# A change to a kernel

A Trainium2 kernel in raw Bass. Each change is traced through the code before it is run; then its result is given, and at the end why.

## The inputs

From the reference program:

~~~python
kernel_name = 'mk_xattn_ffn_d1_seqx_r4_ae4b90'
~~~

The reference program's inputs, by name, type and shape:

~~~text
x: float32 [4, 512, 512]
ctx_512: float32 [4, 512, 128]
L0_xattn_W0: float32 [8, 128, 64]
L0_xattn_a_self0: float32 [8, 64]
L0_xattn_a_neigh0: float32 [8, 64]
L0_xattn_b0: float32 [8, 64]
L0_xattn_W1: float32 [8, 512, 64]
L0_xattn_a_self1: float32 [8, 64]
L0_xattn_a_neigh1: float32 [8, 64]
L0_xattn_b1: float32 [8, 64]
L0_ffn_W1: float32 [2048, 512]
L0_ffn_W2: float32 [512, 2048]
~~~

## The kernel

This version passes the check below. Parts that the changes do not touch are left out, as marked.

~~~python
import concourse.bass as bass
from concourse import mybir
from contextlib import ExitStack
FP32 = mybir.dt.float32
FP16 = mybir.dt.float16
BF16 = mybir.dt.bfloat16
ALU = mybir.AluOpType
ACT = mybir.ActivationFunctionType
AX = mybir.AxisListType
P = 128
G, N, F_IN = 4, 512, 128
H, F_OUT = 8, 64
D = H * F_OUT
FF = 2048
RT = N // P
NT = G * RT
KD = D // P
KF = FF // P
FC = FF // D
HK = KF // 2
# ... lines 21 to 25 left out
ROUND16 = 1536.0
class Chain:
    def __init__(self, eng, sem, base=0):
        self.eng, self.sem, self.base, self.n = eng, sem, base, 0
# ... lines 30 to 32 left out
    def add(self, ins):
        self.n += 1
        ins.then_inc(self.sem, 1)
def general_attention(nc, A, x2, ident, sb, pb, sem):
# ... lines 37 to 40 left out
    hT = sb("gp_hT", [P, KD, N], FP32)
    W = [sb("gp_gat_w0", [P, 1, D], FP32), sb("gp_gat_w1", [P, KD, D], FP32)]
# ... lines 43 to 69 left out
    const_in, x_in, t_out, t_in = sem("g_const_in"), sem("g_x_in"), sem("g_t_out"), sem("g_t_in")
    chain, v_ready, var_ready, rstd_ready, mask_ready = (sem(s) for s in (
        "g_chain", "g_v_ready", "g_var_ready", "g_rstd_ready", "g_mask_ready"))
# ... lines 73 to 80 left out
    with nc.Block() as block:
# ... lines 82 to 106 left out
        def _(pe):
# ... lines 108 to 110 left out
            with pe.Fori(0, G) as g:
                pe.wait_ge(x_in, 32 * g + 32)
                for l in range(2):
                    XT = ctxT if l == 0 else hT
# ... lines 115 to 274 left out
def feed_forward(nc, A, x2, wq, wdeq, ident16, sb, pb, sem):
# ... lines 276 to 292 left out
    hid = sb("gp_hidden", [P, 2, FF], FP32)
    ham = sb("gp_h_absmax", [P, 2, 4], FP32)
# ... lines 295 to 298 left out
    ps_1 = [pb(f"gp_ps_1_{i}", [P, D], FP32) for i in range(2)]
    ps_h = [pb(f"gp_ps_h_{i}", [P, HK * P], FP16) for i in range(2)]
    ps_2 = pb("gp_ps_2", [P, D], FP32)
    half_set, chain, xvar, xrstd, xq, xdq_ready = (sem(s) for s in (
        "f_half_set", "f_chain", "f_xvar", "f_xrstd", "f_xq", "f_xdq"))
    xT, xqT_ready, f1, silu, hq, hT, hqT_a, hqT_b, f2, outr = (sem(s) for s in (
        "f_xT", "f_xqT", "f_f1", "f_silu", "f_hq", "f_hT", "f_hqT_a", "f_hqT_b", "f_f2", "f_out"))
    stored = [sem(f"f_stored{i}") for i in range(2)]
    with nc.Block() as block:
# ... lines 308 to 323 left out
        def _(pe):
# ... lines 325 to 336 left out
            def hidden(n, j, first=False):
                pe.wait_ge(xqT_ready, n + 1)
                for c in range(FC):
                    if not (first and c < 2):
                        pe.wait_ge(silu, FC * n + c - 1)
                    for kc in range(KD):
                        last = nc.tensor.matmul(ps_1[c % 2][:], xqT[:, j, kc, :], w1q[:, kc, c * D:(c + 1) * D],
                                                start=(kc == 0), stop=(kc == KD - 1))
                    last.then_inc(f1, 1)
            def project(n, j, first=False):
# ... lines 347 to 349 left out
                for c in range(HK):
                    last = nc.tensor.transpose(ps_h[0][:, c * P:(c + 1) * P], h16[:, j, c * P:(c + 1) * P], ident16[:])
# ... lines 352 to 354 left out
                for c in range(HK):
                    last = nc.tensor.transpose(ps_h[1][:, c * P:(c + 1) * P],
# ... lines 357 to 361 left out
                for kc in range(KF):
                    if kc == HK:
                        pe.wait_ge(hqT_b, n + 1)
                    last = nc.tensor.matmul(ps_2[:], hqT[:, j, kc, :], w2q[:, kc, :],
# ... lines 366 to 388 left out
        def _(act):
# ... lines 390 to 404 left out
            def copy_hT(n, j):
                act.wait_ge(hT, 2 * n + 1)
                if not (isinstance(n, int) and n < 2):
                    act.wait_ge(f2, n - 1)
                nc.scalar.activation(hqT[:, j, 0:HK].rearrange("p c n -> p (c n)"), ps_h[0][:], ACT.Copy,
                                     bias=-ROUND16).then_inc(hqT_a, 1)
# ... lines 411 to 431 left out
        def _(dve):
            def dequant_x():
                nc.vector.tensor_scalar(xdq[:], xan[:], wdeq[:, 0:1], None, ALU.mult).then_inc(xdq_ready, 1)
            PER_X, PER_T = RT * 4 + 1 + 4, 4
            def prepare_x(g, link):
# ... lines 437 to 449 left out
                for t in range(RT):
                    link.add(nc.vector.tensor_reduce(xam[:, t:t + 1], xc[:, t, :], AX.X, ALU.max,
                                                     apply_absolute_value=True))
# ... lines 453 to 461 left out
                for t in range(RT):
                    qv = q16[:, g % 2, t, :] if isinstance(g, int) else \
                        q16[:, bass.ds(g % 2, 1), t, :].rearrange("p o d -> p (o d)")
                    last = nc.vector.tensor_scalar(qv, xc[:, t, :], xA[:, t:t + 1], ROUND16, ALU.mult, ALU.add)
                last.then_inc(xq, 1)
            def round_h(n, j, link, first=False):
                dve.wait_ge(silu, FC * (n + 1))
                link(nc.vector.tensor_reduce(ham[:, j, 0:1], hid[:, j, :], AX.X, ALU.max, apply_absolute_value=True))
                link(nc.vector.tensor_scalar(ham[:, j, 1:2], ham[:, j, 0:1], QMIN_SCALE, 1.0 / QMAX, ALU.max, ALU.mult))
                link(nc.vector.reciprocal(ham[:, j, 2:3], ham[:, j, 1:2]))
                link(nc.vector.tensor_scalar(ham[:, j, 3:4], ham[:, j, 1:2], wdeq[:, 1:2], None, ALU.mult))
                if not first:
                    dve.wait_ge(hT, 2 * (n - 1))
                nc.vector.tensor_scalar(h16[:, j, :], hid[:, j, :], ham[:, j, 2:3], ROUND16,
                                        ALU.mult, ALU.add).then_inc(hq, 1)
            def copy_hT(n, j, first=False):
                dve.wait_ge(hT, 2 * n + 2)
                if not first:
                    dve.wait_ge(f2, n - 1)
                nc.vector.tensor_scalar(hqT[:, j, HK:KF].rearrange("p c n -> p (c n)"), ps_h[1][:], -ROUND16, None,
                                        ALU.add).then_inc(hqT_b, 1)
            def result(n, j, first=False):
                dve.wait_ge(f2, n + 1)
                if not first:
                    dve.wait_ge(stored[j], 8 * (n - j))
                xv = x2[:, n, :] if isinstance(n, int) else x2[:, bass.ds(n, 1), :].rearrange("p o d -> p (o d)")
                nc.vector.scalar_tensor_tensor(out=res[:, j, :], in0=ps_2[:], scalar=ham[:, j, 3:4], in1=xv,
                                               op0=ALU.mult, op1=ALU.add).then_inc(outr, 1)
# ... lines 490 to 501 left out
            per_g, base = RT * PER_T + PER_X, link.n
# ... lines 503 to 521 left out
def wait(eng, sem, value):
    if not isinstance(value, int) or value > 0:
        eng.wait_ge(sem, value)
# ... lines 525 to 528 left out
def one_neighbour(nc, A, wq, wdeq, ident, ident16, verdict, sb, pb, sem):
    NS = 6
    PC = FF
    X = sb("x_all", [P, NT, D], FP32)
    raw = sb("w_raw", [P, NS, PC], FP32)
    slot = [[0, 1, 2, 3], [4, 5, 0, 1]]
    w16 = sb("w_rounded", [P, 2, PC], FP16)
# ... lines 536 to 538 left out
    ones = sb("ones", [P, P], FP32)
    w0 = sb("w0", [P, D], FP32)
    w1 = sb("w1", [P, KD, D], FP32)
    b0T = sb("b0T", [P, KD], FP32)
# ... lines 543 to 547 left out
    idx = sb("idx", [P, NT, 1], mybir.dt.uint32)
    idx2 = sb("idx2", [P, NT, 1], mybir.dt.uint32)
    cg = sb("ctx_gathered", [P, RT, F_IN], FP32)
    yT = sb("yT", [P, N], FP32)
    E = sb("elu_exp", [P, 2, D], FP32)
    hT = sb("hT", [P, KD, N], FP32)
    gb = sb("gat_out", [P, 2, D], FP32)
    junk = sb("squares", [P, D], FP32)
# ... lines 556 to 566 left out
    nhalf = sb("neg_half", [P, 2], FP32)
    phalf = sb("half", [P, 64], FP32)
    rest = sb("wait_carrier", [P, 1], FP32)
# ... lines 570 to 575 stand in the diff
    b1h = h16[0:96, 0, 0:2 * D].bitcast(BF16).rearrange("p (k d) -> p k d", k=2)
    hqT = sb("hqT", [P, 2, KF, P], BF16)
    res = sb("result", [P, 2, D], FP32)
    norms = sb("norms", [P, 10], FP32)
    rown = sb("ctx_norms", [P, NT], FP32)
# ... lines 581 to 586 stand in the diff
    slack = sb("slack", [P, 1], FP32)
    a_row, b0_row = raw[0:1, 4, :], raw[0:1, 5, 0:D]
    ps_x = pb("ps_x", [P, D], FP16)
    ps_1 = [pb(f"ps_1_{i}", [P, D], FP32) for i in range(2)]
    ps_h = [pb(f"ps_h_{i}", [P, HK * P], FP16) for i in range(2)]
    ps_2 = pb("ps_2", [P, D], FP32)
    ps_g = [pb(f"ps_g{i}", [P, D], FP32) for i in range(2)]
    idx_dram = nc.dram_tensor("idx_scratch", [NT * P, 1], mybir.dt.uint32)
    idx_v = idx_dram.ap().rearrange("(g p t) o -> p g (t o)", g=G, t=RT)
    ctx_rows = A["ctx"].rearrange("g n f -> (g n) f")
    x_v = A["x"].rearrange("g (p t) d -> p g (t d)", t=RT)
    out_v = A["out"].rearrange("g (p t) d -> p g (t d)", t=RT)
    ff_v = [A["ff1"].rearrange("(c p) f -> p c f", p=P), A["ff2"].rearrange("(c p) d -> p c d", p=P)]
# ... lines 600 to 616 stand in the diff
            def load_x(g):
                sp.dma_start(X[:, g * RT:(g + 1) * RT, :].rearrange("p t d -> p (t d)"), x_v[:, g, :]).then_inc(x_in[g], 16)
            def load_piece(i, c):
                dst, src = raw[:, slot[i][c], :], ff_v[i]
                n = KD if i == 0 else KF
                src = src[:, c * n // KD:(c + 1) * n // KD, :].rearrange("p c f -> p (c f)") if i == 0 else \
                    src[:, c * n // KD:(c + 1) * n // KD, :]
                if i:
                    dst = dst.rearrange("p (c f) -> p c f", f=D)
                sp.dma_start(dst, src).then_inc(ff_in[i][c], 16)
            load_x(0)
            sp.dma_start(w0[:], A["w0"]).then_inc(w0_in, 16)
# ... lines 629 to 644 stand in the diff
            sp.wait_ge(rounded, KD + 2)
            sp.dma_start(a_row, A["a_flat"]).then_inc(row_in, 16)
            sp.dma_start(b0_row, A["b0row"]).then_inc(row_in, 16)
            with sp.Fori(0, G) as g:
                for t in range(RT):
                    j = t % 2
                    sp.wait_ge(outr, RT * g + t + 1)
                    sp.dma_start(out_v[:, bass.ds(g, 1), t * D:(t + 1) * D], res[:, j:j + 1, :]).then_inc(stored[j], 16)
            for j in range(2):
                sp.wait_ge(stored[j], 16 * (NT // 2))
        @block.gpsimd
        def _(pool):
            for n, i in enumerate((ident, ident16)):
                nc.gpsimd.memset(i[:], 0.0).then_inc(id_set, 1)
                pool.wait_ge(id_set, 2 * n + 1)
# ... lines 660 to 681 stand in the diff
            def add_x(n, j):
                pool.wait_ge(g1_done, n + 1)
                x = at(X, n)
                nc.gpsimd.tensor_tensor(x, x, gb[:, j, :], ALU.add).then_inc(x2_done, 1)
            def root(m):
                pool.wait_ge(xvar, m + 1)
                nc.gpsimd.tensor_tensor(xrs[:], xve[:], nhalf[:], ALU.pow).then_inc(xrstd, 1)
            second_places(0)
# ... lines 690 to 705 stand in the diff
            nc.gpsimd.tensor_tensor(rms[:], rms[:], phalf[:, 0:NT], ALU.pow).then_inc(pow2_out, 1)
        @block.tensor
        def _(pe):
# ... lines 709 to 725 stand in the diff
                    if t == 0:
                        pe.wait_ge(h0_done, KD * (g + 1))
                    if t >= 2:
                        pe.wait_ge(g1_done, RT * g + t - 1)
                    ps = ps_g[(t + 1) % 2]
                    nc.tensor.matmul(ps[:], sel[:], b1p[:], start=True, stop=False)
                    for c in range(KD):
                        last = nc.tensor.matmul(ps[:], hT[:, c, t * P:(t + 1) * P], w1[:, c, :],
                                                start=False, stop=(c == KD - 1))
                    last.then_inc(g1_mm, 1)
            def transpose_x(n, i):
                if i % 2 == 0:
                    pe.wait_ge(xq, n // 2 + 1 if isinstance(n, int) else (n - i) // 2 + i // 2 + 1)
                wait(pe, xqT_ready, n)
                for c in range(KD):
                    last = nc.tensor.transpose(ps_x[:, c * P:(c + 1) * P],
                                               q16[:, i // 2, i % 2, c * P:(c + 1) * P], ident16[:])
                last.then_inc(xT, 1)
            w1q = wq[0][:].rearrange("p (c f) -> p c f", c=KD)
# ... lines 745 to 750 stand in the diff
                        last = nc.tensor.matmul(ps_1[c % 2][:], xqT[:, j, kc, :], w1q[:, kc, c * D:(c + 1) * D],
                                                start=(kc == 0), stop=(kc == KD - 1))
                    last.then_inc(f1, 1)
            def transpose_h(n, j):
                pe.wait_ge(hq, n + 1)
                for b, copied in enumerate((hqT_a, hqT_b)):
                    wait(pe, copied, n)
                    for c in range(HK):
                        k = b * HK + c
# ... lines 760 to 813 stand in the diff
                act.wait_ge(ff_in[i][c], 16)
                wait(act, asq_done, KD * i + c)
                nc.scalar.activation(hid[:, 1, :], raw[:, slot[i][c], :], ACT.Abs,
                                     accum_out=wsums[:, i, c:c + 1]).then_inc(asq_done, 1)
            def round_piece(i, c):
                n = KD * i + c
# ... lines 820 to 832 stand in the diff
                    nc.scalar.activation(E[:, (t + 1) % 2, :], ps_g[(t + 1) % 2][:], ACT.Exp).then_inc(e1, 1)
            def squares(g):
                act.wait_ge(x_in[g], 16)
                for t in range(RT):
                    n = RT * g + t
                    wait(act, sq_done, n)
                    nc.scalar.activation(junk[:], X[:, n, :], ACT.Square,
                                         accum_out=sumsq[:, n:n + 1]).then_inc(sq_done, 1)
            def copy_xT(n, j):
                act.wait_ge(xT, n + 1)
                wait(act, f1, FC * (n - 1))
                nc.scalar.activation(xqT[:, j].rearrange("p c n -> p (c n)"), ps_x[:], ACT.Copy,
                                     bias=-ROUND16).then_inc(xqT_ready, 1)
            def silus(n, i):
                if i % 2 == 0:
                    act.wait_ge(xdq_ready, (n - i) // 2 + i // 2 + 1)
                wait(act, hq, n - 1)
                for c in range(FC):
                    act.wait_ge(f1, FC * n + c + 1)
                    nc.scalar.activation(hid[:, i % 2, c * D:(c + 1) * D], ps_1[c % 2][:], ACT.Silu,
                                         scale=xdq[:, i // 2, i % 2:i % 2 + 1]).then_inc(silu, 1)
            def copy_hT(n, j):
                act.wait_ge(hTt, 2 * n + 1)
# ... lines 856 to 905 stand in the diff
                link(nc.vector.max(top[:, n, :], X[:, n, :]))
                link(nc.vector.max_index(place[:, n % 2, :], top[:, n, :], X[:, n, :]))
                nc.vector.tensor_scalar(idx[:, n, :], place[:, n % 2, 0:1], float(N - 1), float(n // RT * N),
                                        ALU.min, ALU.add).then_inc(idx_ready, 1)
            def split_b1():
                dve.wait_ge(b_in, 32)
                link(nc.vector.memset(sel[:], 0.0))
                for k in range(3):
                    last = nc.vector.memset(sel[32 * k:32 * k + 1, :], 1.0)
                last.then_inc(sel_set, 1)
# ... lines 916 to 922 left out
            def weight_scale(i):
                dve.wait_ge(asq_done, KD * (i + 1))
                nc.vector.tensor_reduce(wsum[:, i:i + 1], wsums[:, i, :], AX.X, ALU.add).then_inc(summed, 2)
                dve.wait_ge(wtotal, i + 1)
# ... lines 927 to 945 stand in the diff
                    n = RT * g + t
                    k = (t + 1) % 2
                    dve.wait_ge(e1, n + 1)
                    link(nc.vector.tensor_scalar(E[:, k, :], E[:, k, :], 1.0, -1.0, ALU.min, ALU.add))
                    wait(dve, x2_done, n - 1)
                    nc.vector.tensor_tensor(gb[:, t % 2, :], ps_g[k][:], E[:, k, :], ALU.max).then_inc(g1_done, 1)
            def statistics(g, q):
                dve.wait_ge(x2_done, RT * g + 2 * q + 2)
                for t in range(2):
                    link.add(nc.vector.bn_stats(xst[:, t, :], at(X, RT * g + 2 * q + t)))
                dve.wait_ge(chain, link.base + link.n)
# ... lines 957 to 959 left out
                dve.wait_ge(chain, link.base + link.n)
# ... lines 961 to 964 left out
                dve.wait_ge(chain, link.base + link.n)
                link(nc.vector.tensor_reduce(xam[:], xc[:], AX.X, ALU.max, apply_absolute_value=True))
            def round_x(g, q):
                dve.wait_ge(xrstd, 2 * g + q + 1)
                link(nc.vector.tensor_tensor(xan[:], xam[:], xrs[:], ALU.mult))
                link(nc.vector.tensor_scalar(xan[:], xan[:], QMIN_SCALE, 1.0 / QMAX, ALU.max, ALU.mult))
                link(nc.vector.reciprocal(xiv[:], xan[:]))
                link(nc.vector.tensor_tensor(xA[:], xiv[:], xrs[:], ALU.mult))
                wait(dve, silu, FC * (RT * (g - 1) + 2 * q + 2))
                nc.vector.tensor_scalar(xdq[:, q, :], xan[:], wdeq[:, 0:1], None, ALU.mult).then_inc(xdq_ready, 1)
                for t in range(2):
                    last = nc.vector.tensor_scalar(q16[:, q, t, :], xc[:, t, :], xA[:, t:t + 1], ROUND16,
# ... lines 977 to 987 stand in the diff
            def copy_hT(n, j):
                dve.wait_ge(hTt, 2 * n + 2)
                wait(dve, f2, n - 1)
# ... lines 991 to 1026 stand in the diff
                dve.wait_ge(n_mm, 1)
                link.add(nc.vector.memset(sq0[:, 10:16], 0.0))
                link.add(nc.vector.memset(sq0[:, 48:64], 0.0))
                link.add(nc.vector.tensor_reduce(sq0[:, 0:1], ps_g[1][0:1, 0:P], AX.X, ALU.max))
                link(nc.vector.tensor_copy(sq0[:, 2:10], ps_g[0][0:1, 1:9]))
                link.add(nc.vector.tensor_copy(sq0[:, 10:11], ps_g[0][0:1, 0:1]))
                link(nc.vector.tensor_scalar(rms[:], sumsq[:], 1.0 / N, EPS, ALU.mult, ALU.add))
                dve.sem_inc(pow_in, 1)
                dve.sem_inc(pow2_in, 1)
            def bound_rest():
# ... lines 1037 to 1049 left out
            def row_slack():
# ... lines 1051 to 1055 left out
                link(nc.vector.tensor_scalar(far[:, 0, :], far[:, 0, :], 2.0 ** -19, None, ALU.mult))
                link(nc.vector.scalar_tensor_tensor(out=far[:, 0, :], in0=rms[:], scalar=bnd[:], in1=far[:, 0, :],
                                                    op0=ALU.mult, op1=ALU.add))
                link(nc.vector.tensor_tensor(far[:, 1, :], top[:, :, 0], top[:, :, 1], ALU.subtract))
                link(nc.vector.tensor_tensor(far[:, 1, :], far[:, 1, :], far[:, 0, :], ALU.subtract))
                nc.vector.tensor_reduce(slack[:], far[:, 1, :], AX.X, ALU.min).then_inc(v_in, 1)
            link = Chain(dve, chain)
            link.add(nc.vector.memset(ones[:], 1.0))
            dve.wait_ge(chain, link.n)
            dve.sem_inc(ones_set, 1)
            dve.wait_ge(x_in[0], 16)
# ... lines 1067 to 1107 stand in the diff
        def scope(c):
            return (lambda n, s, d: c.enter_context(nc.sbuf_tensor(n, s, d)),
                    lambda n, s, d: c.enter_context(nc.psum_tensor(n, s, d)),
                    lambda n: c.enter_context(nc.semaphore(n)))
        sb, pb, sem = scope(ctx)
        ident = sb("ident", [P, P], FP32)
        ident16 = sb("ident16", [P, P], FP16)
        verdict = sb("verdict", [1, 1], mybir.dt.int32)
        wq = [sb("w1q", [P, KD * FF], BF16), sb("w2q", [P, KF * D], BF16)]
        wdeq = sb("w_dequant", [P, 2], FP32)
# ... lines 1118 to 1154 left out
~~~

## The check

Each version is built for the chip and then run in the instruction-level simulator with its race detector on. The run must end, and the outputs must be finite and agree with the reference within bounds. A version can fail by a data race, a semaphore race, a deadlock, NaN or inf, wrong values, a read of memory that it has not written, or a refusal by the build. The simulator fills memory that was never written with NaN and refuses most reads of bytes that still belong to an earlier tile.

## Change 1, to the kernel above

~~~diff
--- before.py
+++ after.py
@@ -570,6 +570,7 @@
     q16 = sb("x_rounded", [P, 2, 2, D], FP16)
     xqT = sb("xqT", [P, 2, KD, P], BF16)
     hid = sb("hidden", [P, 2, FF], FP32)
+    hmx = sb("h_chunk_max", [P, FC], FP32)
     ham = sb("h_absmax", [P, 2, 4], FP32)
     h16 = sb("h_rounded", [P, 2, FF], FP16)
     b1r = hid[0:96, 0, 0:2 * D].rearrange("p (k d) -> p k d", k=2)
@@ -581,6 +582,7 @@
     sq0 = sb("squared_row", [1, 64], FP32)
     rt0 = sb("root_row", [1, 64], FP32)
     small = sb("small", [1, 16], FP32)
+    warm = sb("warm", [1, 2], FP32)
     bnd = sb("bound", [P, 1], FP32)
     rms = sb("rms", [P, NT], FP32)
     far = sb("far", [P, 2, NT], FP32)
@@ -600,17 +602,24 @@
     names = ("id_set ones_set sel_set half_set chain summed wtotal scaled rounded clipped wq_done idx_ready "
              "b1_ready yT_mm yT_cp h0_mm e0 h0_done g1_mm e1 g1_done sq_done x2_done xvar xrstd xq xdq_ready "
              "xT xqT_ready f1 silu hq hTt hqT_a hqT_b f2 outr asq_done norm_sq norm_ready n_mm pow_in pow_out "
-             "c_ready c_mm v_in v_mm verdict_ready pow2_in pow2_out").split()
+             "c_ready warmed c_mm v_in v_mm verdict_ready pow2_in pow2_out").split()
     S = {n: sem("s_" + n) for n in names}
     (id_set, ones_set, sel_set, half_set, chain, summed, wtotal, scaled, rounded, clipped, wq_done, idx_ready,
      b1_ready, yT_mm, yT_cp, h0_mm, e0, h0_done, g1_mm, e1, g1_done, sq_done, x2_done, xvar, xrstd, xq, xdq_ready,
      xT, xqT_ready, f1, silu, hq, hTt, hqT_a, hqT_b, f2, outr, asq_done, norm_sq, norm_ready, n_mm, pow_in, pow_out,
-     c_ready, c_mm, v_in, v_mm, verdict_ready, pow2_in, pow2_out) = (S[n] for n in names)
+     c_ready, warmed, c_mm, v_in, v_mm, verdict_ready, pow2_in, pow2_out) = (S[n] for n in names)
     x_in = [sem(f"s_x_in{g}") for g in range(G)]
     ff_in = [[sem(f"s_ff_in{i}_{c}") for c in range(KD)] for i in range(2)]
     w0_in, w1_in, b_in, ctx_in, row_in = (sem(f"s_{n}") for n in ("w0_in", "w1_in", "b_in", "ctx_in", "row_in"))
-    idx_out, idx2_in, cg_in = (sem(f"s_{n}") for n in ("idx_out", "idx2_in", "cg_in"))
+    idx_out, cg_in = [sem("s_idx_out0"), sem("s_idx_out")], sem("s_cg_in")
+    idx2_in = [sem(f"s_idx2_in{t}") for t in range(RT)]
     stored = [sem(f"s_stored{i}") for i in range(2)]
+    def store_places(eng, g):
+        eng.dma_start(idx_v[:, g, :], idx[:, g * RT:(g + 1) * RT, :].rearrange("p t o -> p (t o)")).then_inc(idx_out[min(g, 1)], 16)
+    def first_banks(g):
+        if isinstance(g, int) and g < 2:
+            return ps_1[0], [ps_g[1], ps_1[1], ps_g[0], ps_1[0]]
+        return ps_g[0], [ps_g[1], ps_g[0], ps_g[1], ps_g[0]]
     with nc.Block() as block:
         @block.sync
         def _(sp):
@@ -629,16 +638,20 @@
             sp.dma_start(b0T[:], A["b0T"]).then_inc(b_in, 16)
             sp.dma_start(b1[:], A["b"][1].partition_broadcast(96)).then_inc(b_in, 16)
             load_x(1)
+            sp.wait_ge(x_in[0], 16)
             sp.dma_start(w1[:], A["w1"].rearrange("(c p) d -> p c d", p=P)).then_inc(w1_in, 16)
-            for c in range(KD):
-                load_piece(0, c)
+            sp.wait_ge(w1_in, 16)
             load_x(2)
-            for c in range(2):
-                load_piece(1, c)
+            sp.wait_ge(x_in[2], 16)
             load_x(3)
-            for c in range(2, KD):
-                sp.wait_ge(rounded, c - 1)
-                load_piece(1, c)
+            sp.wait_ge(x_in[3], 16)
+            pieces = [(i, c) for i in range(2) for c in range(KD)]
+            for n, (i, c) in enumerate(pieces):
+                if n >= 2:
+                    sp.wait_ge(ff_in[pieces[n - 2][0]][pieces[n - 2][1]], 16)
+                if (i, c) >= (1, 2):
+                    sp.wait_ge(rounded, c - 1)
+                load_piece(i, c)
             sp.wait_ge(rounded, 3)
             sp.dma_start(raw[:, 2, :].rearrange("p (t f) -> p t f", f=F_IN),
                          A["ctx"].rearrange("g (t p) f -> p (g t) f", p=P)).then_inc(ctx_in, 16)
@@ -660,22 +673,25 @@
                 nc.gpsimd.affine_select(out=i[:], in_=i[:], compare_op=ALU.not_equal, fill=1.0, base=0,
                                         pattern=[[-1, P]], channel_multiplier=1).then_inc(id_set, 1)
             nc.gpsimd.memset(nhalf[:], -0.5)
+            nc.gpsimd.memset(warm[:], 0.0).then_inc(id_set, 1)
             nc.gpsimd.memset(phalf[:], 0.5).then_inc(half_set, 1)
             pool.wait_ge(half_set, 1)
             def second_places(g):
-                pool.wait_ge(idx_ready, RT * (g + 1))
-                pool.dma_start(idx_v[:, g, :], idx[:, g * RT:(g + 1) * RT, :].rearrange("p t o -> p (t o)")
-                               ).then_inc(idx_out, 16)
-                pool.wait_ge(idx_out, 16 * (g + 1))
+                if g:
+                    pool.wait_ge(idx_ready, RT * (g + 1))
+                    store_places(pool, g)
+                    pool.wait_ge(idx_out[1], 16 * g)
+                else:
+                    pool.wait_ge(idx_out[0], 16)
                 for t in range(RT):
                     n = RT * g + t
                     nc.gpsimd.indirect_dma_start(
                         out=idx2[:, n, :], out_offset=None, in_=idx_dram.ap(),
-                        in_offset=bass.IndirectOffsetOnAxis(ap=idx[:, n, :], axis=0)).then_inc(idx2_in, 16)
+                        in_offset=bass.IndirectOffsetOnAxis(ap=idx[:, n, :], axis=0)).then_inc(idx2_in[t], 16)
             def gather(g):
-                pool.wait_ge(idx2_in, 16 * RT * (g + 1))
                 wait(pool, yT_mm, g)
                 for t in range(RT):
+                    pool.wait_ge(idx2_in[t], 16 * (g + 1))
                     nc.gpsimd.indirect_dma_start(
                         out=cg[:, t, :], out_offset=None, in_=ctx_rows,
                         in_offset=bass.IndirectOffsetOnAxis(ap=idx2[:, RT * g + t, :], axis=0)).then_inc(cg_in, 16)
@@ -690,16 +706,21 @@
             gather(0)
             second_places(1)
             gather(1)
-            for g in range(G):
-                for t in range(RT):
-                    add_x(RT * g + t, t % 2)
-                    if t % 2:
-                        root(2 * g + t // 2)
-                if g == 0:
-                    second_places(2)
-                    second_places(3)
-                if g + 2 < G:
-                    gather(g + 2)
+            for n in range(2 * RT):
+                add_x(n, n % 2)
+                if n in (RT - 1, RT + 1):
+                    root((n - RT) // 2 + 1)
+            second_places(2)
+            gather(2)
+            second_places(3)
+            for g in range(1, G):
+                for q in range(2):
+                    root(2 * g + q)
+                if g == 1:
+                    gather(3)
+                if g + 1 < G:
+                    for t in range(RT):
+                        add_x(RT * (g + 1) + t, t % 2)
             pool.wait_ge(pow_in, 1)
             nc.gpsimd.tensor_tensor(rt0[:], sq0[:], phalf[0:1, :], ALU.pow).then_inc(pow_out, 1)
             pool.wait_ge(pow2_in, 1)
@@ -709,17 +730,23 @@
             def weight_total(i):
                 pe.wait_ge(summed, 2 * i + 2)
                 nc.tensor.matmul(ps_2[:, i:i + 1], ones[:], wsum[:, i:i + 1], start=True, stop=True).then_inc(wtotal, 1)
-            def gat_first(g):
-                wait(pe, g1_done, RT * g)
+            def gat_transpose(g):
+                if not (isinstance(g, int) and g < 2):
+                    pe.wait_ge(g1_done, RT * g)
                 pe.wait_ge(cg_in, 16 * RT * (g + 1))
                 for t in range(RT):
-                    last = nc.tensor.transpose(ps_g[0][:, t * P:(t + 1) * P], cg[:, t, :], ident[:])
+                    last = nc.tensor.transpose(first_banks(g)[0][:, t * P:(t + 1) * P], cg[:, t, :], ident[:])
                 last.then_inc(yT_mm, 1)
-                pe.wait_ge(yT_cp, g + 1)
-                for c in range(KD):
-                    if c >= 2:
+            def gat_first(g, pieces=range(KD)):
+                early = isinstance(g, int) and g < 2
+                for c in pieces:
+                    if c == 0:
+                        pe.wait_ge(yT_cp, g + 1)
+                    if early and c in (0, 2):
+                        wait(pe, g1_done, RT * g - 1 + c // 2)
+                    if not early and c >= 2:
                         pe.wait_ge(h0_done, KD * g + c - 1)
-                    nc.tensor.matmul(ps_g[(c + 1) % 2][:], w0[:, c * P:(c + 1) * P], yT[:],
+                    nc.tensor.matmul(first_banks(g)[1][c][:], w0[:, c * P:(c + 1) * P], yT[:],
                                      start=True, stop=True).then_inc(h0_mm, 1)
             def gat_second(g, tiles):
                 for t in tiles:
@@ -745,6 +772,8 @@
             w2q = wq[1][:].rearrange("p (c d) -> p c d", c=KF)
             def hidden(n, j):
                 pe.wait_ge(xqT_ready, n + 1)
+                if isinstance(n, int) and n == 0:
+                    pe.wait_ge(h0_done, KD * 2)
                 for c in range(FC):
                     wait(pe, silu, FC * n + c - 1)
                     for kc in range(KD):
@@ -760,54 +789,77 @@
                         last = nc.tensor.transpose(ps_h[b][:, c * P:(c + 1) * P], h16[:, j, k * P:(k + 1) * P],
                                                    ident16[:])
                     last.then_inc(hTt, 1)
-            def project(n, j):
-                wait(pe, outr, n)
-                pe.wait_ge(hqT_a, n + 1)
-                for kc in range(KF):
-                    if kc == HK:
-                        pe.wait_ge(hqT_b, n + 1)
+            def project(n, j, part):
+                if part == 0:
+                    wait(pe, outr, n)
+                pe.wait_ge((hqT_a, hqT_b)[part], n + 1)
+                for kc in range(part * HK, (part + 1) * HK):
                     last = nc.tensor.matmul(ps_2[:], hqT[:, j, kc, :], w2q[:, kc, :],
                                             start=(kc == 0), stop=(kc == KF - 1))
-                last.then_inc(f2, 1)
-            def body(g, final=False):
+                if part == 1:
+                    last.then_inc(f2, 1)
+            def body(g, gat=True, final=False):
                 for i in range(RT):
                     n = RT * g + i
+                    transpose_h(n, i % 2)
                     if not (final and i == RT - 1):
                         hidden(n + 1, (i + 1) % 2)
-                    if not final and i < 2:
-                        if i == 0:
-                            gat_first(g + 1)
-                        gat_second(g + 1, (2 * i, 2 * i + 1))
-                    transpose_h(n, i % 2)
+                    if gat and i == 0:
+                        gat_transpose(g + 1)
+                    project(n, i % 2, 0)
+                    if gat and i == 0:
+                        gat_first(g + 1, (0, 1))
+                    if final and i == RT - 1:
+                        slack_row()
+                    project(n, i % 2, 1)
+                    if gat and i == 0:
+                        gat_first(g + 1, (2, 3))
+                    if gat and i in (1, 2):
+                        gat_second(g + 1, (2 * i - 2,))
                     if not (final and i >= 2):
                         transpose_x(n + 2, (i + 2) % RT)
-                    project(n, i % 2)
+                    if gat and i in (1, 2):
+                        gat_second(g + 1, (2 * i - 1,))
+                    if final and i == 1:
+                        norm_sums()
+                    if final and i == 2:
+                        spread_bound()
+            def norm_sums():
+                pe.wait_ge(norm_ready, 1)
+                nc.tensor.matmul(ps_g[0][0:1, 0:9], ones[:, 0:1], norms[:, 1:10], start=True, stop=True)
+                nc.tensor.transpose(ps_g[1][0:1, 0:P], norms[:, 0:1], ident[:]).then_inc(n_mm, 1)
+            def spread_bound():
+                pe.wait_ge(c_ready, 1)
+                nc.tensor.matmul(ps_g[0][:, 16:17], ones[0:1, :], small[0:1, 8:9], start=True, stop=True).then_inc(c_mm, 1)
+            def slack_row():
+                pe.wait_ge(v_in, 1)
+                nc.tensor.transpose(ps_g[1][0:1, 0:P], slack[:], ident[:]).then_inc(v_mm, 1)
             pe.wait_ge(id_set, 4)
             pe.wait_ge(ones_set, 1)
             pe.wait_ge(w0_in, 16)
+            gat_transpose(0)
             gat_first(0)
             pe.wait_ge(w1_in, 16)
             pe.wait_ge(sel_set, 1)
             pe.wait_ge(b1_ready, 1)
-            gat_second(0, range(RT))
+            gat_second(0, (0, 1, 2))
+            gat_transpose(1)
+            gat_second(0, (3,))
+            gat_first(1)
+            gat_second(1, (0,))
             weight_total(0)
+            gat_second(1, (1, 2))
             transpose_x(0, 0)
+            gat_second(1, (3,))
             transpose_x(1, 1)
             pe.wait_ge(wq_done, KD)
             hidden(0, 0)
             weight_total(1)
             pe.wait_ge(scaled, 2)
-            body(0)
+            body(0, gat=False)
             with pe.Fori(1, G - 1) as g:
                 body(g)
-            pe.wait_ge(norm_ready, 1)
-            nc.tensor.matmul(ps_g[0][0:1, 0:9], ones[:, 0:1], norms[:, 1:10], start=True, stop=True)
-            nc.tensor.transpose(ps_g[1][0:1, 0:P], norms[:, 0:1], ident[:]).then_inc(n_mm, 1)
-            pe.wait_ge(c_ready, 1)
-            nc.tensor.matmul(ps_g[0][:, 16:17], ones[0:1, :], small[0:1, 8:9], start=True, stop=True).then_inc(c_mm, 1)
-            body(G - 1, final=True)
-            pe.wait_ge(v_in, 1)
-            nc.tensor.transpose(ps_g[1][0:1, 0:P], slack[:], ident[:]).then_inc(v_mm, 1)
+            body(G - 1, gat=False, final=True)
         @block.scalar
         def _(act):
             def sum_piece(i, c):
@@ -820,13 +872,22 @@
                 wait(act, wq_done, n - 1)
                 nc.scalar.activation(w16[:, c % 2, :], raw[:, slot[i][c], :], ACT.Copy, scale=wscale[:, i:i + 1],
                                      bias=ROUND16).then_inc(rounded, 1)
+            def copy_yT(g):
+                act.wait_ge(yT_mm, g + 1)
+                wait(act, h0_mm, KD * g)
+                nc.scalar.copy(yT[:], first_banks(g)[0][:]).then_inc(yT_cp, 1)
             def gat_first(g):
-                act.wait_ge(yT_mm, g + 1)
-                nc.scalar.copy(yT[:], ps_g[0][:]).then_inc(yT_cp, 1)
                 for c in range(KD):
                     act.wait_ge(h0_mm, KD * g + c + 1)
-                    nc.scalar.activation(E[:, (c + 1) % 2, :], ps_g[(c + 1) % 2][:], ACT.Exp,
+                    if isinstance(g, int) and g < 2:
+                        if c >= 2:
+                            act.wait_ge(h0_done, KD * g + c - 1)
+                        else:
+                            wait(act, g1_done, RT * g - 1 + c if g else 0)
+                    nc.scalar.activation(E[:, (c + 1) % 2, :], first_banks(g)[1][c][:], ACT.Exp,
                                          bias=b0T[:, c:c + 1]).then_inc(e0, 1)
+            def warm_silu():
+                nc.scalar.activation(warm[0:1, 1:2], warm[0:1, 0:1], ACT.Silu).then_inc(warmed, 1)
             def gat_second(g, tiles):
                 for t in tiles:
                     act.wait_ge(g1_mm, RT * g + t + 1)
@@ -856,50 +917,76 @@
                 wait(act, f2, n - 1)
                 nc.scalar.activation(hqT[:, j, 0:HK].rearrange("p c n -> p (c n)"), ps_h[0][:], ACT.Copy,
                                      bias=-ROUND16).then_inc(hqT_a, 1)
-            def body(g, final=False):
+            def body(g, gat=True, final=False, between=()):
                 for i in range(RT):
                     n = RT * g + i
+                    copy_hT(n, i % 2)
                     if not (final and i == RT - 1):
                         silus(n + 1, (i + 1) % RT)
-                    if not final and i < 2:
-                        if i == 0:
-                            gat_first(g + 1)
-                        gat_second(g + 1, (2 * i, 2 * i + 1))
-                    copy_hT(n, i % 2)
+                    if gat and i == 0:
+                        copy_yT(g + 1)
+                        gat_first(g + 1)
+                    if gat and i in (1, 2):
+                        gat_second(g + 1, (2 * i - 2,))
                     if not (final and i >= 2):
                         copy_xT(n + 2, i % 2)
+                    if gat and i in (1, 2):
+                        gat_second(g + 1, (2 * i - 1,))
+                    if gat and i < 3:
+                        act.wait_ge(warmed, 3 * (g - 1) + i + 1)
+                        warm_silu()
+                    if i < len(between):
+                        between[i]()
+            def square_ctx():
+                act.wait_ge(ctx_in, 16)
+                nc.scalar.activation(raw[:, 3, :], raw[:, 2, :], ACT.Square).then_inc(norm_sq, 1)
+                nc.scalar.activation(junk[:], w0[:], ACT.Square, accum_out=norms[:, 1:2]).then_inc(norm_sq, 1)
+                nc.scalar.activation(raw[:, 0, :], w1[:].rearrange("p c d -> p (c d)"), ACT.Square).then_inc(norm_sq, 1)
+            def square_rows():
+                act.wait_ge(row_in, 32)
+                nc.scalar.activation(raw[0:1, 1, :], a_row, ACT.Square).then_inc(norm_sq, 1)
+                act.wait_ge(norm_sq, 4)
+                nc.scalar.activation(junk[0:1, :], b0_row, ACT.Square, accum_out=sq0[:, 1:2]).then_inc(norm_sq, 1)
+            act.wait_ge(id_set, 5)
+            warm_silu()
+            squares(0)
+            act.wait_ge(idx_ready, RT)
+            store_places(act, 0)
+            squares(1)
+            squares(2)
+            squares(3)
             act.wait_ge(b_in, 32)
-            squares(0)
+            copy_yT(0)
             gat_first(0)
             for t in range(RT):
+                gat_second(0, (t,))
+                if t == 2:
+                    copy_yT(1)
                 sum_piece(0, t)
-                gat_second(0, (t,))
+            gat_first(1)
+            gat_second(1, (0,))
             act.wait_ge(scaled, 1)
-            for c in range(KD):
-                round_piece(0, c)
-            squares(1)
+            round_piece(0, 0)
+            gat_second(1, (1,))
+            round_piece(0, 1)
+            gat_second(1, (2,))
             copy_xT(0, 0)
+            round_piece(0, 2)
+            gat_second(1, (3,))
             copy_xT(1, 1)
+            round_piece(0, 3)
+            for c in range(2):
+                sum_piece(1, c)
             silus(0, 0)
-            for c in range(KD):
+            for c in range(2, KD):
                 sum_piece(1, c)
             act.wait_ge(scaled, 2)
             for c in range(KD):
                 round_piece(1, c)
-            squares(2)
-            squares(3)
-            body(0)
-            act.wait_ge(ctx_in, 16)
-            nc.scalar.activation(raw[:, 3, :], raw[:, 2, :], ACT.Square).then_inc(norm_sq, 1)
-            nc.scalar.activation(junk[:], w0[:], ACT.Square, accum_out=norms[:, 1:2]).then_inc(norm_sq, 1)
-            nc.scalar.activation(raw[:, 0, :], w1[:].rearrange("p c d -> p (c d)"), ACT.Square).then_inc(norm_sq, 1)
-            act.wait_ge(row_in, 32)
-            nc.scalar.activation(raw[0:1, 1, :], a_row, ACT.Square).then_inc(norm_sq, 1)
-            act.wait_ge(norm_sq, 4)
-            nc.scalar.activation(junk[0:1, :], b0_row, ACT.Square, accum_out=sq0[:, 1:2]).then_inc(norm_sq, 1)
+            body(0, gat=False)
             with act.Fori(1, G - 1) as g:
                 body(g)
-            body(G - 1, final=True)
+            body(G - 1, gat=False, final=True, between=(square_ctx, square_rows))
         @block.vector
         def _(dve):
             def index(n):
@@ -927,19 +1014,19 @@
                 link(nc.vector.tensor_scalar(wdeq[:, i:i + 1], ps_2[:, i:i + 1], 1.0 / (D * FF), QMIN_SCALE,
                                              ALU.mult, ALU.max))
                 nc.vector.reciprocal(wscale[:, i:i + 1], wdeq[:, i:i + 1]).then_inc(scaled, 1)
-            def clip_pieces(i):
-                for c in range(KD):
-                    dve.wait_ge(rounded, KD * i + c + 1)
-                    link(nc.vector.tensor_scalar(w16[:, c % 2, :], w16[:, c % 2, :], ROUND16 - 1, ROUND16 + 1,
-                                                 ALU.max, ALU.min))
-                    nc.vector.tensor_scalar(wq[i][:, c * PC:(c + 1) * PC], w16[:, c % 2, :], -ROUND16, None,
-                                            ALU.add).then_inc(wq_done, 1)
+            def clip_piece(i, c):
+                dve.wait_ge(rounded, KD * i + c + 1)
+                link(nc.vector.tensor_scalar(w16[:, c % 2, :], w16[:, c % 2, :], ROUND16 - 1, ROUND16 + 1,
+                                             ALU.max, ALU.min))
+                nc.vector.tensor_scalar(wq[i][:, c * PC:(c + 1) * PC], w16[:, c % 2, :], -ROUND16, None,
+                                        ALU.add).then_inc(wq_done, 1)
             def gat_first(g):
                 for c in range(KD):
                     k = (c + 1) % 2
+                    ps = first_banks(g)[1][c]
                     dve.wait_ge(e0, KD * g + c + 1)
                     link(nc.vector.tensor_scalar(E[:, k, :], E[:, k, :], 1.0, -1.0, ALU.min, ALU.add))
-                    nc.vector.scalar_tensor_tensor(out=hT[:, c, :], in0=ps_g[k][:], scalar=b0T[:, c:c + 1],
+                    nc.vector.scalar_tensor_tensor(out=hT[:, c, :], in0=ps[:], scalar=b0T[:, c:c + 1],
                                                    in1=E[:, k, :], op0=ALU.add, op1=ALU.max).then_inc(h0_done, 1)
             def gat_second(g, tiles):
                 for t in tiles:
@@ -977,11 +1064,14 @@
                                                    ALU.mult, ALU.add)
                 last.then_inc(xq, 1)
             def round_h(n, j):
-                dve.wait_ge(silu, FC * (n + 1))
-                link(nc.vector.tensor_reduce(ham[:, j, 0:1], hid[:, j, :], AX.X, ALU.max, apply_absolute_value=True))
+                for c in range(FC):
+                    dve.wait_ge(silu, FC * n + c + 1)
+                    link.add(nc.vector.tensor_reduce(hmx[:, c:c + 1], hid[:, j, c * D:(c + 1) * D], AX.X, ALU.max,
+                                                     apply_absolute_value=True))
+                dve.wait_ge(chain, link.base + link.n)
+                link(nc.vector.tensor_reduce(ham[:, j, 0:1], hmx[:], AX.X, ALU.max))
                 link(nc.vector.tensor_scalar(ham[:, j, 1:2], ham[:, j, 0:1], QMIN_SCALE, 1.0 / QMAX, ALU.max, ALU.mult))
                 link(nc.vector.reciprocal(ham[:, j, 2:3], ham[:, j, 1:2]))
-                link.add(nc.vector.tensor_scalar(ham[:, j, 3:4], ham[:, j, 1:2], wdeq[:, 1:2], None, ALU.mult))
                 wait(dve, hTt, 2 * (n - 1))
                 nc.vector.tensor_scalar(h16[:, j, :], hid[:, j, :], ham[:, j, 2:3], ROUND16,
                                         ALU.mult, ALU.add).then_inc(hq, 1)
@@ -991,36 +1081,43 @@
                 nc.vector.tensor_scalar(hqT[:, j, HK:KF].rearrange("p c n -> p (c n)"), ps_h[1][:], -ROUND16, None,
                                         ALU.add).then_inc(hqT_b, 1)
             def result(n, j):
-                dve.wait_ge(chain, link.base + link.n)
+                link(nc.vector.tensor_scalar(ham[:, j, 3:4], ham[:, j, 1:2], wdeq[:, 1:2], None, ALU.mult))
                 dve.wait_ge(f2, n + 1)
                 wait(dve, stored[j], 8 * (n - j))
                 nc.vector.scalar_tensor_tensor(out=res[:, j, :], in0=ps_2[:], scalar=ham[:, j, 3:4], in1=at(X, n),
                                                op0=ALU.mult, op1=ALU.add).then_inc(outr, 1)
-            def body(g, final=False, between=()):
-                between = list(between)
+            def body(g, gat=True, final=False, between=()):
                 for i in range(RT):
                     n = RT * g + i
-                    round_h(n, i % 2)
                     if not (isinstance(n, int) and n == 0):
                         result(n - 1, (i - 1) % 2)
-                    if not final:
-                        if i == 0:
-                            gat_first(g + 1)
-                        if i < 2:
-                            gat_second(g + 1, (2 * i, 2 * i + 1))
-                        if i in (1, 2):
-                            statistics(g + 1, i - 1)
                     copy_hT(n, i % 2)
-                    if not final and i in (1, 2):
-                        round_x(g + 1, i - 1)
-                    if between:
-                        between.pop(0)()
+                    if i == 0:
+                        round_x(g, 1)
+                    if not (final and i == RT - 1):
+                        round_h(n + 1, (i + 1) % 2)
+                    if gat and i == 0:
+                        gat_first(g + 1)
+                    if not final and i == 2:
+                        statistics(g + 1, 0)
+                    if gat and i in (1, 2):
+                        gat_second(g + 1, (2 * i - 2,))
+                    if not final and i == 2:
+                        round_x(g + 1, 0)
+                    if gat and i in (1, 2):
+                        gat_second(g + 1, (2 * i - 1,))
+                    if not final and i == 3:
+                        statistics(g + 1, 1)
+                    if i < len(between):
+                        between[i]()
             def norm_squares():
-                dve.wait_ge(norm_sq, 5)
+                dve.wait_ge(norm_sq, 3)
                 link(nc.vector.tensor_reduce(rown[:], raw[:, 3, :].rearrange("p (t f) -> p t f", f=F_IN), AX.X, ALU.add))
                 link.add(nc.vector.tensor_reduce(norms[:, 0:1], rown[:], AX.X, ALU.max))
                 link.add(nc.vector.tensor_reduce(norms[:, 2:10], raw[:, 0, :].rearrange("p (c h o) -> p h c o", c=KD, o=F_OUT),
                                                  AX.XY, ALU.add))
+            def row_squares():
+                dve.wait_ge(norm_sq, 5)
                 link(nc.vector.tensor_reduce(sq0[:, 16:48], raw[0:1, 1, :].rearrange("p (a o) -> p a o", o=F_OUT), AX.X, ALU.add))
                 dve.sem_inc(norm_ready, 1)
             def bound():
@@ -1067,41 +1164,49 @@
             for t in range(RT):
                 index(t)
             split_b1()
-            dve.wait_ge(x_in[1], 16)
-            for t in range(RT):
-                index(RT + t)
+            for g in (1, 2):
+                dve.wait_ge(x_in[g], 16)
+                for t in range(RT):
+                    index(RT * g + t)
             dve.wait_ge(w0_in, 16)
             gat_first(0)
-            gat_second(0, (0, 1))
-            gat_second(0, (2, 3))
+            dve.wait_ge(x_in[3], 16)
+            for t in range(RT):
+                gat_second(0, (t,))
+                index(RT * 3 + t)
+            gat_first(1)
             weight_scale(0)
             statistics(0, 0)
+            gat_second(1, (0,))
             round_x(0, 0)
+            clip_piece(0, 0)
+            gat_second(1, (1,))
+            clip_piece(0, 1)
+            gat_second(1, (2,))
             statistics(0, 1)
-            round_x(0, 1)
-            clip_pieces(0)
-            for g in range(2, G):
-                dve.wait_ge(x_in[g], 16)
-                for t in range(RT):
-                    index(RT * g + t)
+            clip_piece(0, 2)
+            gat_second(1, (3,))
+            clip_piece(0, 3)
+            round_h(0, 0)
             weight_scale(1)
-            clip_pieces(1)
-            body(0)
-            norm_squares()
+            for c in range(KD):
+                clip_piece(1, c)
+            body(0, gat=False)
             base = link.n
-            per_g = RT * 4 + KD + RT + 2 * (2 + 1 + 2 + 2 + 1) + 2 * 4
+            per_g = RT * (FC + 4) + KD + RT + 2 * (2 + 1 + 2 + 2 + 1) + 2 * 4
             with dve.Fori(1, G - 1) as g:
                 link = Chain(dve, chain, base + (g - 1) * per_g)
                 body(g)
                 assert link.n == per_g, (link.n, per_g)
             link = Chain(dve, chain, base + (G - 2) * per_g)
-            bound()
-            bound_rest()
-            body(G - 1, final=True, between=[row_slack])
-            result(NT - 1, (NT - 1) % 2)
+            def bounds():
+                bound()
+                bound_rest()
+            body(G - 1, gat=False, final=True, between=(norm_squares, row_squares, bounds, row_slack))
             dve.wait_ge(v_mm, 1)
             link(nc.vector.tensor_reduce(small[:, 9:10], ps_g[1][0:1, 0:P], AX.X, ALU.min))
             nc.vector.tensor_scalar(verdict[:], small[:, 9:10], 0.0, None, ALU.is_gt).then_inc(verdict_ready, 1)
+            result(NT - 1, (NT - 1) % 2)
             dve.wait_ge(verdict_ready, 1)
 def attention_and_feed_forward(nc, A):
     with ExitStack() as ctx:
~~~

### Trace

1. The diff, hunk by hunk.
- Allocations: `hmx` [P, FC] FP32 (16 bytes per partition) and `warm` [1, 2].
- Semaphores: `warmed` is added, `idx_out` becomes two semaphores, `idx2_in` becomes one per `t`. `store_places` and `first_banks` are new; the latter uses `ps_1` for groups 0 and 1.
- SP: loads are throttled by waits on `x_in`, `w1_in` and `ff_in`.
- Pool: `warm` is cleared, `second_places` and `gather` have new waits, and the order of `add_x`, `root` and `gather` is rewritten.
- PE: `gat_first` is split, `project` is halved, groups 0 and 1 move before `body(0)`, and the norm matmuls move into the last body.
- ACT: the matching order, with `warm_silu`.
- DVE: `round_h` reduces per chunk, `clip_piece` is split out, and `body` is reordered around `result`, `copy_hT`, `round_x`, `round_h`, `gat_second` and `statistics`.

2. Does `warm` have a writer before its first read? Pool runs `memset(warm[:], 0.0).then_inc(id_set, 1)` as the fifth increment, and ACT runs `act.wait_ge(id_set, 5)` before `warm_silu()`. The next Silu waits `3 * (g - 1) + i + 1` = 1 at g=1, i=0, which the first one supplied. At g=2, i=0 the wait is 4, supplied by four earlier calls. Counts agree.

3. `hmx`: four reduces write columns 0 to 3, then `dve.wait_ge(chain, link.base + link.n)` stands before the reduce of `hmx[:]`. All four columns are written. The next `round_h` overwrites `hmx` after a `link` that waited for its reader.

4. Index traffic. `store_places(act, 0)` follows `act.wait_ge(idx_ready, RT)`, and Pool waits `idx_out[0]` at 16. For g=1..3 Pool waits `idx_out[1]` at 16, 32, 48. `gather(g)` waits each `idx2_in[t]` at 16·(g+1), and `second_places(g+1)` is issued only after `gather(g)` took those waits, except that group 3 is issued after `gather(2)`, which is the same rule. No semaphore has two loads in flight.

5. Early banks. For g=0 the transposes go to `ps_1[0]` and the four products to `ps_g[1], ps_1[1], ps_g[0], ps_1[0]`. Piece 3 overwrites `ps_1[0]`, but `pe.wait_ge(yT_cp, g + 1)` came at piece 0, so ACT has read it. `gat_transpose(1)` writes `ps_1[0]` after `gat_second(0, ...)`, whose t=0 waited `h0_done` at 4, so DVE has read piece 3. `hidden(0)` waits `h0_done` at 8 before it touches `ps_1`. The banks are ordered.

6. Prologue order between Pool and DVE. Pool runs `add_x(0..3)`, and at n=3 `root((3 - 4) // 2 + 1)` = `root(0)`. Then come `add_x(4)`, `add_x(5)`, `root(1)`, `add_x(6)`, `add_x(7)`.
DVE runs `statistics(0, 0)` (xvar 1), `gat_second(1, (0,))` (g1_done 5), then `round_x(0, 0)`, which needs xrstd 1. Pool's `root(0)` stands after `add_x(3)`, needing only g1_done 4. It goes.
DVE's `gat_second(1, (2,))` waits x2_done 5, given by `add_x(4)`; `statistics(0, 1)` gives xvar 2, so `root(1)` goes. `gat_second(1, (3,))` waits x2_done 6, given by `add_x(5)`. The prologue interleaving is sound.

7. `body(0, gat=False)`. DVE at i=0 runs `round_x(0, 1)`, needing xrstd 2, which `root(1)` gave. At i=2 it runs `statistics(1, 0)` (xvar 3) and `round_x(1, 0)` (xrstd 3). Pool by then has done `second_places(2)`, `gather(2)` (yT_mm 2 reached in the prologue) and `second_places(3)` (idx_ready 16, reached in the prologue), then `root(2)`. At i=3 `statistics(1, 1)` gives xvar 4, and `root(3)` gives xrstd 4. So xrstd is 4 at the end, after four roots.

8. First trip of the Fori, g=1 on DVE. Is the same interleaving kept for group 2? Pool's Python loop at g=1 issues, in this order: `root(2)`, `root(3)`, `gather(3)`, then `add_x(RT * (g + 1) + t, t % 2)` = `add_x(8)`, `add_x(9)`, `add_x(10)`, `add_x(11)`. Only at g=2 does it issue `root(4)`.
`add_x(n)` begins with `pool.wait_ge(g1_done, n + 1)`, so `add_x(11)` needs g1_done 12. `gather(3)` needs yT_mm 3, which PE gives by `gat_transpose(2)` in its i=0, so Pool gets through it.

9. DVE, g=1. At i=0: `round_x(1, 1)` (xrstd 4, available), `gat_first(2)`. At i=1: `gat_second(2, (0,))` and `gat_second(2, (1,))`, so g1_done reaches 9 and 10, with x2_done 7 and 8 required and held since the prologue.
At i=2 the lines run in the order `statistics(g + 1, 0)`, `gat_second(g + 1, (2 * i - 2,))`, `round_x(g + 1, 0)`, `gat_second(g + 1, (2 * i - 1,))`. `statistics(2, 0)` waits x2_done 10: `add_x(8)` and `add_x(9)` supply it, and xvar becomes 5. `gat_second(2, (2,))` is n=10, waits x2_done 9, and raises g1_done to 11. Then `round_x(2, 0)` executes `dve.wait_ge(xrstd, 2 * g + q + 1)` = 5.

10. Who supplies the fifth xrstd? Only `root` increments it (`.then_inc(xrstd, 1)`), and the fifth is `root(4)`. Pool has done `add_x(10)` at g1_done 11 and stands at `add_x(11)`, waiting g1_done 12. The twelfth increment of g1_done is `gat_second(2, (3,))`, which DVE issues after `round_x(2, 0)`.
So Pool waits on DVE and DVE waits on Pool. Each queue blocks at its wait: the program of each engine is one in-order stream, so neither can pass on. The xvar wait of `root(4)` is already met; the place of `root(4)` behind `add_x(11)` is the whole trouble.

11. Does anything break the cycle? Step 6 shows that group 1 avoided it by putting its roots among the `add_x` calls (`n in (RT - 1, RT + 1)`); the loop from g=1 on keeps no such place. No other printed line increments `xrstd` or `g1_done`. The cycle depends on no timing, so it holds on every schedule.

12. Remaining places, briefly. The `per_g` count: `round_h` now adds FC + 3 links and `result` one, giving RT·(FC + 4), as written. `norm_squares` waits norm_sq 3 for three ACT writes issued in order. These concern builds or instants that do not remove the cycle.

13. Weighing: the early banks and the split semaphores close at the quoted waits, and no fault certain to come earlier appeared in the printed prologue. The certain fault is the wait cycle in the first loop trip, DVE at `round_x(2, 0)` for xrstd 5 and Pool at `add_x(11)` for g1_done 12. The forecast is a hang.

Verdict before the run: it deadlocks (chance of passing: 3 in 100).

### Result

The version deadlocked.

~~~text
DeadlockException: Deadlock detected!
simulate(): machine quiescent with 17 timeline(s) still parked — deadlock:
  core 0 I-1636: parked on SemWait { wait: SyncWait { sync_type: semaphore, id: 127, ant_name: Some("s_xT"), wait_mode: sem_ge_reg, wait_value: None, wait_reg: Some("Activation_tmp_1633") }, receive_overhead_ns: 4 }
  core 0 I-2477: parked on SemWait { wait: SyncWait { sync_type: semaphore, id: 124, ant_name: Some("s_xrstd"), wait_mode: sem_ge_reg, wait_value: None, wait_reg: Some("DVE_tmp_2474") }, receive_overhead_ns: 7 }
  core 0 I-300: parked on SemWait { wait: SyncWait { sync_type: semaphore, id: 120, ant_name: Some("s_g1_done"), wait_mode: sem_ge_imm, wait_value: Some(12), wait_reg: None }, receive_overhead_ns: 35 }
[cut]
~~~

## Trying a fix

Step 10 found it: `s_g1_done` at 12 is Pool's `add_x(11)`, the DVE register wait on `s_xrstd` is `round_x(2, 0)`. ACT's `s_xT` wait fits dependent `copy_xT(8)`; the list is cut. Pool must run `root(4)` before `add_x(11)`, and `root(6)` before `add_x(15)`; PE and ACT already assume this order.

~~~diff
--- before.py
+++ after.py
@@ -714,12 +714,12 @@
             gather(2)
             second_places(3)
-            for g in range(1, G):
-                for q in range(2):
-                    root(2 * g + q)
-                if g == 1:
-                    gather(3)
-                if g + 1 < G:
-                    for t in range(RT):
-                        add_x(RT * (g + 1) + t, t % 2)
+            root(2)
+            root(3)
+            gather(3)
+            for g in range(2, G):
+                for t in range(RT):
+                    add_x(RT * g + t, t % 2)
+                    if t % 2:
+                        root(2 * g + t // 2)
             pool.wait_ge(pow_in, 1)
             nc.gpsimd.tensor_tensor(rt0[:], sq0[:], phalf[0:1, :], ALU.pow).then_inc(pow_out, 1)
~~~

`root(4)` now needs only xvar 5, which `statistics(2, 0)` gives after `add_x(9)`; xrstd 5 then frees `round_x(2, 0)` and, through xq, `transpose_x(8, 0)`. `root(5)` follows `add_x(11)` and x2_done 12. Group 3 repeats this, and the totals stay eight roots and sixteen additions. No count or buffer changes. The remaining risk is a race or deadlock later in the reordered last body, or a race report that the hang hid. Chance of passing: 80 in 100.

The patched version passed the check.

The pass confirms that `root(4)` and `root(6)` ahead of the last two additions of their groups end the hang, in the simulator; the patched version was not run on a chip. The patch cures the fault. It gives up no overlap that the printed DVE order allows: `add_x(10)` now follows `root(4)`, but its `g1_done` 11 was raised only behind `statistics(2, 0)` anyway. No run tested the group 3 order alone.

## Why change 1 failed

The deciding rule follows from the code's waits: a queue blocked at one wait cannot reach a later instruction. The Trainium skill's PSUM page calls the VectorE and GpSimdE queues strict FIFO.

Before the change Pool issued `root(2 * g + t // 2)` after every odd `t`, so the first root of a group never stood behind its last two additions.

The cycle needs nothing of the simulator, so a chip would hang too (not run).

The trace in hindsight. Steps 9 and 10 decided it, and their counts hold on recounting: `g1_done` 11 against 12, `xrstd` 4 against 5, and `x2_done` 10 for `statistics(2, 0)`.

Step 4 is false in "No semaphore has two loads in flight": `gather` issues RT = 4 indirect loads on `cg_in`. `gat_transpose` waits for their full sum, `16 * RT * (g + 1)`, so no fault follows.

Step 11 is false in "group 1 avoided it by putting its roots among the `add_x` calls": the roots placed there are `root(0)` and `root(1)`, of group 0. Group 1's `root(2)` and `root(3)` follow all eight `add_x` calls. No cycle arises there because DVE has raised `g1_done` to 8 before `round_x(1, 0)`. Step 1 is loose in "groups 0 and 1 move before `body(0)`": group 0 stood there already. Neither slip touches the cycle.

Step 3 rested on the left-out body of `Chain`'s call. The counts of `xvar` in steps 6, 7, 9 and 10 and in the fix rest on left-out lines of `statistics`, since no printed line increments `xvar`.

The result settles the Pool and DVE cycle. The pass of the patched version supports the early banks and split semaphores in the simulator only.

Step 10 looked at Pool and DVE alone. PE also puts `transpose_x(8, 0)`, which needs xq 5 from `round_x(2, 0)`, ahead of `gat_second(2, (3,))`. Restoring only the DVE order would therefore have left a wait cycle through PE.

To carry over. When instructions are reordered on one in-order engine, list for each semaphore the instruction that gives the awaited count and what stands ahead of it in its queue. Do this for the first loop trip as well as the prologue, since here the prologue kept the interleaving and the loop dropped it.
